# A change to a kernel

A Trainium2 kernel in Tile for eight cores. Each change is traced through the code before it is run; then its result is given, and at the end why.

## The inputs

From the reference program:

~~~python
kernel_name = 'mk_conv_preact_d2_conv_nhwc32_4b165c'
def setup_float32(seed: int = 0):
    np.random.seed(seed)
    _w = jnp.asarray
    def _rec_inputs():
        import jax
        import jax.numpy as jnp
        _gk = jax.random.key(0)
        x = -0.0002928 + 1 * jax.random.normal(jax.random.fold_in(_gk, 1), (16, 256, 32, 32), jnp.float32)
        return x
    x = _rec_inputs()
    def _L0_conv_setup():
        import jax, jax.numpy as jnp
        import numpy as np
        B, C, W, H = (16, 256, 32, 32)
        HEADS = 4
        key = jax.random.key(0)
        ks = jax.random.split(key, 9)
        d = C // HEADS
        return {'x': jax.random.normal(ks[0], (B, C, W, H), jnp.float32), 'Wq': jax.random.normal(ks[1], (C, C), jnp.float32) * 0.05, 'bq': jax.random.normal(ks[2], (C,), jnp.float32) * 0.05, 'Wk': jax.random.normal(ks[3], (C, C), jnp.float32) * 0.05, 'bk': jax.random.normal(ks[4], (C,), jnp.float32) * 0.05, 'Wv': jax.random.normal(ks[5], (C, C), jnp.float32) * 0.05, 'bv': jax.random.normal(ks[6], (C,), jnp.float32) * 0.05, 'rel_h': jax.random.normal(ks[7], (1, HEADS, d, 1, H), jnp.float32), 'rel_w': jax.random.normal(ks[8], (1, HEADS, d, W, 1), jnp.float32)}
    _L0_conv_all = _L0_conv_setup()
    _L0_conv_in = {k: v for k, v in _L0_conv_all.items() if k in ('Wq', 'bq', 'Wk', 'bk', 'Wv', 'bv', 'rel_h', 'rel_w', )}
    del _L0_conv_all
    def _L1_conv_setup():
        import jax, jax.numpy as jnp
        import numpy as np
        B, C, W, H = (16, 256, 32, 32)
        HEADS = 4
        key = jax.random.key(0)
        ks = jax.random.split(key, 9)
        d = C // HEADS
        return {'x': jax.random.normal(ks[0], (B, C, W, H), jnp.float32), 'Wq': jax.random.normal(ks[1], (C, C), jnp.float32) * 0.05, 'bq': jax.random.normal(ks[2], (C,), jnp.float32) * 0.05, 'Wk': jax.random.normal(ks[3], (C, C), jnp.float32) * 0.05, 'bk': jax.random.normal(ks[4], (C,), jnp.float32) * 0.05, 'Wv': jax.random.normal(ks[5], (C, C), jnp.float32) * 0.05, 'bv': jax.random.normal(ks[6], (C,), jnp.float32) * 0.05, 'rel_h': jax.random.normal(ks[7], (1, HEADS, d, 1, H), jnp.float32), 'rel_w': jax.random.normal(ks[8], (1, HEADS, d, W, 1), jnp.float32)}
    _L1_conv_all = _L1_conv_setup()
    _L1_conv_in = {k: v for k, v in _L1_conv_all.items() if k in ('Wq', 'bq', 'Wk', 'bk', 'Wv', 'bv', 'rel_h', 'rel_w', )}
    del _L1_conv_all
    return {
        "x": x,
        "L0_conv_Wq": _L0_conv_in["Wq"],
        "L0_conv_bq": _L0_conv_in["bq"],
        "L0_conv_Wk": _L0_conv_in["Wk"],
        "L0_conv_bk": _L0_conv_in["bk"],
        "L0_conv_Wv": _L0_conv_in["Wv"],
        "L0_conv_bv": _L0_conv_in["bv"],
        "L0_conv_rel_h": _L0_conv_in["rel_h"],
        "L0_conv_rel_w": _L0_conv_in["rel_w"],
        "L1_conv_Wq": _L1_conv_in["Wq"],
        "L1_conv_bq": _L1_conv_in["bq"],
        "L1_conv_Wk": _L1_conv_in["Wk"],
        "L1_conv_bk": _L1_conv_in["bk"],
        "L1_conv_Wv": _L1_conv_in["Wv"],
        "L1_conv_bv": _L1_conv_in["bv"],
        "L1_conv_rel_h": _L1_conv_in["rel_h"],
        "L1_conv_rel_w": _L1_conv_in["rel_w"],
    }
def setup_inputs():
    return {k: jnp.asarray(v).astype(jnp.bfloat16) for k, v in setup_float32(0).items()}
~~~

## The kernel

This version passes the check below. Parts that the changes do not touch are left out, as marked.

~~~python
import concourse.bass as bass
import concourse.tile as tile
from concourse import mybir
from concourse.libnrt import PhysicalAddress, get_dma_mask_from_physical, logical_to_physical_core_id
BF = mybir.dt.bfloat16
F32 = mybir.dt.float32
I32 = mybir.dt.int32
ALU = mybir.AluOpType
AF = mybir.ActivationFunctionType
AX = mybir.AxisListType
ET = mybir.EngineType
NB = 2
HEADS, D = 4, 64
N = 1024
CT = 2
GROUPS = 16
PARTS = ((0, 512), (512, 256), (768, 256))
N_ARMS = 256
EPS = 1e-5
RECIP_LO, RECIP_HI = 1e-34, 1e25
WV_NORM = 100.0
CHECKS = 16 * 8 + 4
LNAMES = ("L0_conv_", "L1_conv_")
def input_shard_spec():
    return {"x": (("core_a", "core_b", "hbm"), None, None, None)}
class Net:
    def __init__(self, tc, ins, outs, fast, tag):
        self.tc, self.nc, self.ins, self.outs = tc, tc.nc, ins, outs
        self.fast, self.tag = fast, tag
        self.xh, self.vt, self.x1, self.zt, self.pt, self.ot, self.av = {}, {}, {}, {}, {}, {}, {}
        self.outt, self.ab, self.sq, self.gtmp = {}, {}, {}, {}
    def pools(self, stack):
        tc, t = self.tc, self.tag
        e = stack.enter_context
        self.const = e(tc.tile_pool(name=t + "const", bufs=1))
        self.work = e(tc.tile_pool(name=t + "work", bufs=2))
        PS = bass.MemoryType.PSUM
        self.ps_s = e(tc.tile_pool(name=t + "pss", bufs=2, space=PS))
        self.ps_av = e(tc.tile_pool(name=t + "psav", bufs=2, space=PS))
        self.ps_m = e(tc.tile_pool(name=t + "psm", bufs=2, space=PS))
    def load(self):
        nc, ins, cp = self.nc, self.ins, self.const
        self.x = [cp.tile([128, CT, N], BF, name=f"x{b}") for b in range(NB)]
        xin = ins["x"].rearrange("b (k p) w h -> b p k (w h)", p=128)
        nc.sync.dma_start(out=self.x[0][:, 0, :], in_=xin[0, :, 0, :])
        nc.scalar.dma_start(out=self.x[0][:, 1, 0:512], in_=xin[0, :, 1, 0:512])
        nc.sync.dma_start(out=self.x[0][:, 1, 512:N], in_=xin[0, :, 1, 512:N])
        nc.scalar.preload_act_table_set("natural_log_exp_and_others")
        self.wn = {(l, w): cp.tile([128, CT, 256], BF, name=f"wn{l}{w}") for l in range(2) for w in "qkv"}
        self.bqk16 = cp.tile([128, 2, HEADS], BF, name="bqk16")
        self.bv16 = cp.tile([128, 2, CT], BF, name="bv16")
        self.b0 = cp.tile([96, 2, D], BF, name="b0")
        self.rh = cp.tile([64, 2, HEADS, 32], BF, name="rh")
        self.rw = cp.tile([64, 2, HEADS, 32], BF, name="rw")
        def weight(l, w, q):
            q.dma_start(out=self.wn[l, w][:], in_=ins[LNAMES[l] + "W" + w].rearrange("(k p) c -> p k c", p=128))
        def rels(l, q):
            q.dma_start(out=self.rh[:, l], in_=ins[LNAMES[l] + "rel_h"].rearrange("a e d b h -> d (a e) (b h)"))
            q.dma_start(out=self.rw[:, l], in_=ins[LNAMES[l] + "rel_w"].rearrange("a e d w b -> d (a e) (w b)"))
        def biases(l, q):
            L = LNAMES[l]
            with nc.allow_non_contiguous_dma(reason="bias columns"):
                q.dma_start(out=self.bqk16[0:64, l], in_=ins[L + "bq"].rearrange("(e d) -> d e", d=D))
                q.dma_start(out=self.bqk16[64:128, l], in_=ins[L + "bk"].rearrange("(e d) -> d e", d=D))
                q.dma_start(out=self.bv16[:, l], in_=ins[L + "bv"].rearrange("(k p) -> p k", p=128))
        weight(0, "q", nc.sync)
        weight(0, "k", nc.sync)
        rels(0, nc.sync)
        for i, w in enumerate("qk"):
            nc.sync.dma_start(out=self.b0[64:96, i], in_=ins[LNAMES[0] + "b" + w][0:D].unsqueeze(0).to_broadcast([32, D]))
        weight(0, "v", nc.sync)
        nc.sync.dma_start(out=self.x[1][:], in_=xin[1])
        for l in range(2):
            biases(l, nc.sync)
        rels(1, nc.sync)
        for w in "qkv":
            weight(1, w, nc.sync)
        self.busy = cp.tile([128, 512], BF, name="busy")
        self.ident = cp.tile([128, 128], BF, name="ident")
        self.ones = cp.tile([128, 128], F32, name="ones")
        self.ones16 = cp.tile([128, 128], BF, name="ones16")
        self.eps = cp.tile([128, 1], F32, name="eps")
        self.zero = cp.tile([128, GROUPS], F32, name="zero")
        self.half = cp.tile([128, GROUPS], F32, name="half")
        nc.gpsimd.memset(self.half[:], -0.5)
        nc.vector.memset(self.busy[:], 0.0)
        nc.vector.memset(self.ident[:], 0.0)
        nc.gpsimd.affine_select(out=self.ident[:], in_=self.ident[:], compare_op=ALU.not_equal, fill=1.0,
                                base=0, pattern=[[-1, 128]], channel_multiplier=1)
        nc.vector.memset(self.ones16[:], 1.0)
        nc.vector.memset(self.ones[:], 1.0)
        nc.vector.memset(self.eps[:], EPS)
        nc.vector.memset(self.zero[:], 0.0)
        self.bqk = [cp.tile([128, HEADS], F32, name=f"bqk{l}") for l in range(2)]
        self.bv = [cp.tile([128, CT], F32, name=f"bv{l}") for l in range(2)]
        self.R = cp.tile([128, CHECKS], F32, name="recips")
        self.wz = [cp.tile([128, CT, HEADS, 128], BF, name=f"wz{l}") for l in range(2)]
        self.wv = [cp.tile([128, CT, 256], BF, name=f"wv{l}") for l in range(2)]
        self.y = [[cp.tile([128, 32, 32], BF, name=f"y{l}{h}") for h in range(HEADS)] for l in range(2)]
        self.st = {}
    def bias_casts(self, l):
        nc = self.nc
        nc.gpsimd.tensor_copy(self.bqk[l][:], self.bqk16[:, l])
        nc.gpsimd.tensor_copy(self.bv[l][:], self.bv16[:, l])
    def first_head(self):
        nc, cp, wk, x = self.nc, self.const, self.work, self.x[0]
        self.onehot = cp.tile([96, 32], BF, name="onehot")
        oneg = cp.tile([128, GROUPS], F32, name="oneg")
        gmean = cp.tile([128, 4, GROUPS, 2], F32, name="gmean")
        eye32 = cp.tile([32, 32], F32, name="eye32")
        with nc.allow_low_precision("one-hot"):
            nc.vector.tensor_reduce(self.onehot[:], self.ident[0:96].rearrange("p (a h) -> p h a", a=4), axis=AX.X,
                                    op=ALU.add)
        nc.vector.tensor_reduce(oneg[:], self.ident[:].rearrange("p (a g t) -> p g a t", a=4, t=2), axis=AX.XY,
                                op=ALU.add)
        nc.vector.tensor_scalar(gmean[:], oneg[:].unsqueeze(1).unsqueeze(3).to_broadcast([128, 4, GROUPS, 2]),
                                1.0 / (2 * 32 * 256), None, op0=ALU.mult)
        nc.vector.tensor_copy(eye32[:], self.ident[0:32, 0:32])
        sums = self.ps_av.tile([128, 2, 32], F32, name="tsums", tag="av")
        s = wk.tile([128, 2], F32, name="tsum", tag="tsum")
        def add_up(i, src, k, cs=range(8)):
            for c in cs:
                nc.tensor.matmul(sums[:, i], src[:, c * 128:(c + 1) * 128], self.ones16[:, 0:32],
                                 start=i == 0 and k == 0 and c == 0, stop=k == CT - 1 and c == 7,
                                 skip_group_check=True)
        sq = [wk.tile([128, N], BF, name=f"sqb{k}", tag=f"sqb{k}", bufs=1) for k in range(CT)]
        for c in (slice(0, 512), slice(512, 768)):
            nc.scalar.activation(sq[0][:, c], x[:, 0, c], AF.Square)
        for k, c in ((0, slice(768, N)), (1, slice(0, 512)), (1, slice(512, N))):
            nc.vector.tensor_tensor(sq[k][:, c], x[:, k, c], x[:, k, c], op=ALU.mult)
        early = self.ps_av.tile([128, 512], F32, name="early", tag="av")
        def warm(ps, *widths):
            for n in widths:
                nc.tensor.matmul(ps[:, 0:n], self.busy[:, 0:128], self.busy[:, 0:n], start=True, stop=True)
        warm(early, 512, 512, 512, 512, 256)
        add_up(0, x[:, 0], 0)
        warm(early, 512)
        add_up(0, x[:, 1], 1, range(4))
        add_up(1, sq[0], 0, (6, 7, 0, 1, 2, 3))
# ... lines 140 to 143 left out
        nc.vector.tensor_copy(s[:], sums[:, :, 0])
        self.wtrans(0, "q", "s", (0,))
        self.wtrans(0, "k", "v", (0,))
        cps = self.ps_av.tile([128, 2], F32, name="cps", tag="av")
        nc.tensor.matmul(cps[:], gmean[:].rearrange("p a g t -> p (a g t)"), s[:], start=True, stop=True)
        wsp = self.ps_av.tile([64, 128], F32, name="wsp", tag="av")
        for k in range(CT):
            nc.tensor.matmul(wsp[:], self.ones16[:, 0:64], self.wz[0][:, k, 0, :], start=k == 0, stop=k == CT - 1)
        zps = []
        for hf in range(2):
            c = slice(hf * 512, hf * 512 + 512)
            zps.append(self.ps_s.tile([128, 512], F32, name=f"zps0{hf}", tag="s"))
            for k in range(CT):
                nc.tensor.matmul(zps[hf][:], self.wz[0][:, k, 0, :], x[:, k, c], start=k == 0, stop=False)
        evacs = self.wtrans(0, "q", "s", (1,), True) + self.wtrans(0, "k", "s", (1,), True)
        co = wk.tile([128, 8], F32, name="co", tag="co")
        nc.scalar.activation(co[:, 1:2], cps[:, 0:1], AF.Square)
        nc.vector.scalar_tensor_tensor(co[:, 2:3], cps[:, 1:2], co[:, 1:2], self.zero[:, 0:1], op0=ALU.subtract,
                                       op1=ALU.max)
        mean = wk.tile([128, 1], F32, name="mean", tag="mean")
        nc.vector.tensor_copy(mean[:], cps[:, 0:1])
        wsb = wk.tile([64, 128], F32, name="wsb", tag="wsb")
        fold = wk.tile([96, 128], BF, name="fold", tag="fold")
        nc.vector.tensor_scalar(wsb[:], wsp[:], mean[0:64], -1.0, op0=ALU.mult, op1=ALU.mult)
        nc.vector.tensor_copy(fold[0:64], wsb[:])
        nc.vector.tensor_tensor(fold[32:64], wsb[32:64], fold[32:64], op=ALU.subtract)
        nc.scalar.activation(co[:, 3:4], co[:, 2:3], AF.Ln, bias=self.eps[:])
        nc.scalar.activation(co[:, 5:6], co[:, 3:4], AF.Exp, scale=-0.5)
        nc.scalar.activation(co[:, 4:5], co[:, 3:4], AF.Exp, scale=0.5)
        diag = wk.tile([32, 2, 32], F32, name="diag", tag="diag")
        nc.scalar.activation(diag[:, 0], eye32[:], AF.Copy, scale=co[0:32, 5:6])
        nc.scalar.activation(fold[64:96], self.b0[64:96].rearrange("p a d -> p (a d)"), AF.Copy, scale=co[64:96, 4:5])
        nc.vector.scalar_tensor_tensor(co[:, 6:7], mean[:], -1.0, co[:, 5:6], op0=ALU.mult, op1=ALU.mult)
        ab = [cp.tile([128, 32], F32, name=f"ab0{i}") for i in range(2)]
        rps = [self.ps_av.tile([128, 32], F32, name=f"rps{i}", tag="av") for i in range(2)]
        nc.tensor.matmul(rps[0][:], self.ones[0:32], diag[:, 0], start=True, stop=True)
        nc.scalar.copy(ab[0][:], rps[0][:])
        nc.scalar.activation(diag[:, 1], eye32[:], AF.Copy, scale=co[0:32, 6:7])
        for f in evacs:
            f()
        self.zt[0] = wk.tile([128, N], BF, name="z", tag="z", bufs=3)
        z = self.zt[0]
        yf = self.y[0][0][64:128].rearrange("p w h -> p (w h)")
        v3 = "p (w h) -> p w h"
        for hf in range(2):
            nc.tensor.matmul(zps[hf][:], fold[:], self.onehot[:].unsqueeze(1).to_broadcast([96, 16, 32]), start=False,
                             stop=True)
        nc.tensor.matmul(rps[1][:], self.ones[0:32], diag[:, 1], start=True, stop=True)
        late = self.ps_av.tile([128, 512], F32, name="late", tag="av")
        warm(late, 512, 512)
        vevacs = self.wtrans(0, "v", "s", (0, 1), True)
        for hf in range(2):
            c = slice(hf * 512, hf * 512 + 512)
            nc.vector.tensor_tensor(z[:, c].rearrange(v3, h=32), zps[hf][:].rearrange(v3, h=32),
                                    ab[0][:].unsqueeze(1).to_broadcast([128, 16, 32]), op=ALU.mult)
            if hf == 0:
                nc.scalar.copy(ab[1][:], rps[1][:])
            (nc.scalar.copy if hf == 0 else nc.vector.tensor_copy)(yf[:, c], z[0:64, c])
        for f in vevacs:
            f()
        self.ab[0] = [ab[i][:].unsqueeze(1) for i in range(2)]
    def rel(self, l, h):
        shp = [64, 32, 32]
        self.nc.gpsimd.tensor_tensor(
            self.y[l][h][0:64], self.rh[:, l, h, :].unsqueeze(1).to_broadcast(shp),
            self.rw[:, l, h, :].unsqueeze(2).to_broadcast(shp), op=ALU.add)
    def wtrans(self, l, w, eng, kos=(0, 1), later=False):
        nc = self.nc
        evacs = []
        cp = nc.vector.tensor_copy if eng == "v" else nc.scalar.copy
        for ko in kos:
            ps = self.ps_m.tile([128, CT, 128], BF, name="wps", tag="m")
            for kc in range(CT):
                nc.tensor.transpose(ps[:, kc, :], self.wn[l, w][:, ko, kc * 128:(kc + 1) * 128], self.ident[:])
            if w == "v":
                dst, src = self.wv[l][:, :, ko * 128:(ko + 1) * 128], ps[:]
            else:
                o = 0 if w == "q" else 64
                dst, src = self.wz[l][:, :, 2 * ko:2 * ko + 2, o:o + 64], ps[:].rearrange("c k (e d) -> c k e d", d=D)
            evacs.append(lambda dst=dst, src=src: cp(dst, src))
            if not later:
                evacs.pop()()
        return evacs
    def gn_src(self, b, l):
        return self.x[b] if l == 0 else self.x1[b]
    def gn_square(self, b, l, k):
        x = self.gn_src(b, l)[:, k, :]
        sq = self.sq[b, k] = self.work.tile([128, N], F32, name="sq", tag="sq")
        self.nc.gpsimd.tensor_tensor(sq[:], x, x, op=ALU.mult)
    def gn_sums(self, b, l, k):
        nc, wk = self.nc, self.work
        x = self.gn_src(b, l)[:, k, :]
        if k == 0:
            self.st[b] = wk.tile([128, CT, 2, GROUPS], F32, name="st", tag="st")
        nc.vector.tensor_reduce(self.st[b][:, k, 0], x.rearrange("p (w g t) -> p g w t", g=GROUPS, t=2), axis=AX.XY,
                                op=ALU.add)
    def gn_squares(self, b, k):
        self.nc.vector.tensor_reduce(self.st[b][:, k, 1],
                                     self.sq[b, k][:].rearrange("p (w g t) -> p g w t", g=GROUPS, t=2), axis=AX.XY,
                                     op=ALU.add)
    def gn_both(self, b):
        pool, st = self.nc.gpsimd, self.st[b]
        both = self.work.tile([128, 2, GROUPS], F32, name="gboth", tag="gboth")
        self.both = [self.work.tile([128, 2, GROUPS], BF, name=f"gpair{i}", tag=f"gpair{i}") for i in range(2)]
        pool.tensor_tensor(both[:], st[:, 0], st[:, 1], op=ALU.add)
        pool.tensor_copy(self.both[0][:], both[:])
        pool.tensor_tensor(self.both[1][:], both[:], self.both[0][:], op=ALU.subtract)
    def gn_coef(self, b):
        nc, wk, st = self.nc, self.work, self.st[b]
        both = self.both
        ps = self.ps_m.tile([128, 2, GROUPS], F32, name="gnps", tag="m")
        for i in range(2):
            nc.tensor.matmul(ps[:], self.ones16[:], both[i][:], start=i == 0, stop=i == 1)
        m = wk.tile([128, 2, GROUPS], F32, name="gm", tag="gm")
        v = wk.tile([128, GROUPS], F32, name="gv", tag="gv")
        ab = wk.tile([128, 2, GROUPS], F32, name="gab", tag="gab")
        nc.vector.tensor_scalar(m[:], ps[:], 1.0 / (2 * 32 * 256), None, op0=ALU.mult)
        nc.vector.tensor_tensor(v[:], m[:, 0], m[:, 0], op=ALU.mult)
        nc.vector.tensor_tensor(v[:], m[:, 1], v[:], op=ALU.subtract)
        nc.vector.tensor_scalar(v[:], v[:], 0.0, EPS, op0=ALU.max, op1=ALU.add)
        self.gn = m, v, ab
    def gn_coef2(self, b):
        nc = self.nc
        m, v, ab = self.gn
        nc.gpsimd.tensor_tensor(ab[:, 0], v[:], self.half[:], op=ALU.pow)
        nc.gpsimd.tensor_tensor(ab[:, 1], m[:, 0], ab[:, 0], op=ALU.mult)
        nc.gpsimd.tensor_tensor(ab[:, 1], self.zero[:], ab[:, 1], op=ALU.subtract)
        self.ab[b] = [ab[:, i].unsqueeze(1).unsqueeze(3) for i in range(2)]
    def gn_apply(self, b, l, hf, parts=((0, 0), (0, 1), (1, 0), (1, 1)), sub=slice(0, 512)):
        nc, wk = self.nc, self.work
        x = self.gn_src(b, l)
        if hf == 0 and parts[0] == (0, 0) and sub.start == 0:
            self.xh[b] = wk.tile([128, CT, N], BF, name="xh", tag="xh", bufs=2)
        xh = self.xh[b]
        a, o = self.ab[b]
        if len(a.shape) == 4:
            view, shp = (lambda t: t.rearrange("p (w g t) -> p w g t", g=GROUPS, t=2)), [128, (sub.stop - sub.start) // 32, GROUPS, 2]
        else:
            view, shp = (lambda t: t.rearrange("p (w h) -> p w h", h=32)), [128, (sub.stop - sub.start) // 32, 32]
        c = slice(hf * 512 + sub.start, hf * 512 + sub.stop)
        for k, add in parts:
            e1 = nc.gpsimd if k else nc.vector
            if add:
                e1.tensor_tensor(view(xh[:, k, c]), view(self.gtmp[k][:, sub]), o.to_broadcast(shp), op=ALU.add)
            else:
                self.gtmp[k] = wk.tile([128, 512], F32, name="gtmp", tag=f"gtmp{k}", bufs=2)
                e1.tensor_tensor(view(self.gtmp[k][:, sub]), view(x[:, k, c]), a.to_broadcast(shp), op=ALU.mult)
    def projz(self, t, width=512):
        nc = self.nc
        b, l, h = self.unit(t)
        tiles = {}
        def step(half, c, k):
            if c == 0 and k == 0:
                if half == 0:
                    self.zt[t] = self.work.tile([128, N], BF, name="z", tag="z", bufs=3)
                tiles[half] = self.ps_m.tile([128, 512], F32, name="zps", tag="m")
            z, ps = self.zt[t], tiles[half]
            nc.tensor.matmul(ps[:, c:c + width], self.wz[l][:, k, h, :],
                             self.xh[b][:, k, half * 512 + c:half * 512 + c + width], start=k == 0, stop=k == CT - 1)
            if c + width == 512 and k == CT - 1:
                cols = slice(half * 512, half * 512 + 512)
                nc.vector.tensor_scalar(z[:, cols], ps[:], self.bqk[l][:, h:h + 1], None, op0=ALU.add)
                yf = self.y[l][h][64:128].rearrange("p w h -> p (w h)")
                nc.vector.tensor_copy(yf[:, cols], z[0:64, cols])
        return [lambda a=(half, c, k): step(*a) for half in range(2) for c in range(0, 512, width) for k in range(CT)]
    def projv(self, b, l):
        nc = self.nc
        tiles = {}
        def step(j):
            jp, i = j // 2, j % 2
            if j == 0:
                v = self.work.tile([128, 8, HEADS, D + 1], BF, name="vt", tag="vt", bufs=2)
                nc.gpsimd.memset(v[:, :, :, D:D + 1], 1.0)
                self.vt[b] = v
            if i == 0:
                tiles[jp] = self.ps_m.tile([128, 2, HEADS, D], F32, name="vps", tag="m")
            ps = tiles[jp]
            for k in range(CT):
                nc.tensor.matmul(ps[:, i].rearrange("p e d -> p (e d)"), self.xh[b][:, k, j * 128:(j + 1) * 128],
                                 self.wv[l][:, k, :], start=k == 0, stop=k == CT - 1)
            if i == 1:
                nc.vector.tensor_copy(self.vt[b][:, 2 * jp:2 * jp + 2, :, 0:D], ps[:])
        return [lambda j=j: step(j) for j in range(8)]
    def unit(self, t):
        b, l = ((0, 0), (1, 0), (0, 1), (1, 1))[t // 4]
        return b, l, t % 4
    def score(self, t, j):
        nc = self.nc
        b, l, h = self.unit(t)
        if j == 0:
            self.pt[t] = self.work.tile([128, 8, N], BF, name="pt", tag="pt", bufs=3)
        ps = self.ps_s.tile([128, N], F32, name="sps", tag="s")
        yf = self.y[l][h][:].rearrange("p w h -> p (w h)")
        for i in range(2):
            c = slice(i * 512, i * 512 + 512)
            nc.tensor.matmul(ps[:, c], self.zt[t][:, j * 128:(j + 1) * 128], yf[:, c], start=True, stop=True)
        nc.scalar.activation(self.pt[t][:, j], ps[:], AF.Exp)
    def score_last(self, t, s):
        nc = self.nc
        b, l, h = self.unit(t)
        if s == 0:
            self.pt[t] = self.work.tile([128, 8, N], BF, name="pt", tag="pt", bufs=3)
# ... lines 346 to 349 left out
        ps = self.ps_s.tile([128, blocks, w], F32, name="sps", tag="s")
        q = self.y[l][h][:].rearrange("p w h -> p (w h)")[:, c0:c0 + w]
        for i in range(blocks):
            nc.tensor.matmul(ps[:, i], self.zt[t][:, (j0 + i) * 128:(j0 + i + 1) * 128], q, start=True, stop=True)
        step = blocks // 2 if s == 7 else blocks
        for i in range(0, blocks, step):
            nc.scalar.activation(self.pt[t][:, j0 + i:j0 + i + step, c0:c0 + w], ps[:, i:i + step], AF.Exp)
    def score_safe(self, t, m):
        nc, wk = self.nc, self.work
        b, l, h = self.unit(t)
        if m == 0:
            self.pt[t] = wk.tile([128, 8, N], BF, name="pt", tag="pt", bufs=3)
        ps = self.ps_s.tile([128, N], F32, name="sps", tag="s")
        yf = self.y[l][h][:].rearrange("p w h -> p (w h)")
        for i in range(2):
            nc.tensor.matmul(ps[:, i * 512:(i + 1) * 512], yf[:, m * 128:(m + 1) * 128],
                             self.zt[t][:, i * 512:(i + 1) * 512], start=True, stop=True)
        mx = wk.tile([128, 1], F32, name="mx", tag="mx")
        nc.vector.tensor_reduce(mx[:], ps[:], axis=AX.X, op=ALU.max)
        nc.vector.tensor_scalar(mx[:], mx[:], -1.0, None, op0=ALU.mult)
        pr = wk.tile([128, N], BF, name="pr", tag="pr")
        nc.scalar.activation(pr[:], ps[:], AF.Exp, bias=mx[:])
        for q in range(2):
            tp = self.ps_m.tile([128, 4, 128], BF, name="ptp", tag="m")
# ... lines 374 to 377 left out
    def attnv(self, t, m, js=range(8)):
        nc = self.nc
        b, l, h = self.unit(t)
        if m % 4 == 0 and js[0] == 0:
            self.av[t] = self.ps_av.tile([128, 4, D + 1], F32, name="av", tag="av")
        av = self.av[t]
        for j in js:
            nc.tensor.matmul(av[:, m % 4, :], self.pt[t][:, j, m * 128:(m + 1) * 128], self.vt[b][:, j, h, :],
                             start=j == 0, stop=j == 7)
        if m % 4 == 3 and js[-1] == 7:
            self.normalize(t, m - 3, 4, av)
    def attnv_last(self, t, part, js):
# ... lines 390 to 393 left out
        if js[0] == 0:
            self.av[t, part] = self.ps_av.tile([128, n, D + 1], F32, name="av", tag="av")
        av = self.av[t, part]
# ... lines 397 to 403 left out
    def normalize(self, t, m0, n, av):
        nc = self.nc
        if t % 2 == 0 and m0 == 0:
            self.ot[t // 2] = self.work.tile([128, 8, 128], BF, name="o", tag="o", bufs=3)
        o = self.ot[t // 2]
        r = self.R[:, t * 8 + m0:t * 8 + m0 + n]
        nc.vector.reciprocal(r, av[:, :, D])
        c0 = (t % 2) * D
        nc.vector.tensor_tensor(o[:, m0:m0 + n, c0:c0 + D], av[:, :, 0:D], r.unsqueeze(2).to_broadcast([128, n, D]),
                                op=ALU.mult)
    def finish(self, t, half, rows=slice(0, 128), cols=None, split=False):
# ... lines 415 to 419 left out
        tiles = []
        def step(q):
            if q == 0:
                tiles.append(self.ps_m.tile([128, width], BF, name="fps", tag="m"))
            ps = tiles[0]
            for i in range(q * width // 256, (q + 1) * width // 256):
                nc.tensor.transpose(ps[0:rows.stop, i * 128:(i + 1) * 128],
                                    self.ot[t // 2][:, cols.start // 128 + i, 0:rows.stop], self.ident[:])
            if q == 1 and not split:
                evac()
        def evac():
            ps = tiles[0]
            if l == 0:
                if k == 0 and half == 0:
                    self.x1[b] = self.work.tile([128, CT, N], F32, name="x1", tag="x1", bufs=2)
                base, o = self.x[b], self.x1[b][:, k, cols]
            else:
                if half == 0 and rows.start == 0:
                    self.outt[b, k] = self.work.tile([128, N], BF, name="outt", tag="outt", bufs=4)
                base, o = self.x1[b], self.outt[b, k][rows, cols]
            nc.vector.scalar_tensor_tensor(o, ps[rows], self.bv[l][rows, k:k + 1], base[rows, k, cols], op0=ALU.add,
                                           op1=ALU.add)
        return [lambda q=q: step(q) for q in range(2)] + ([evac] if split else [])
    def value_norms(self):
        nc = self.nc
        for l in range(2):
            r = self.R[:, 128 + 2 * l:130 + 2 * l]
            nc.vector.tensor_reduce(r, self.wn[l, "v"][:], axis=AX.X, op=ALU.add, apply_absolute_value=True)
            nc.vector.tensor_scalar(r, r, RECIP_HI / WV_NORM, 1.0, op0=ALU.mult, op1=ALU.add)
    def count_good(self, i, lo, hi):
        nc, wk = self.nc, self.work
        eng = nc.gpsimd if i else nc.vector
        if i == 0:
            self.good = wk.tile([128, 1], BF, name="good", tag="good")
        g = wk.tile([128, hi - lo], BF, name="inwin", tag=f"inwin{i}")
        eng.tensor_scalar(g[:], self.R[:, lo:hi], RECIP_LO, None, op0=ALU.is_ge)
        if i:
            h = wk.tile([128, hi - lo], BF, name="below", tag="below")
            eng.tensor_scalar(h[:], self.R[:, lo:hi], RECIP_HI, None, op0=ALU.is_le)
            self.good2 = [g, h]
        else:
            eng.scalar_tensor_tensor(g[:], self.R[:, lo:hi], RECIP_HI, g[:], op0=ALU.is_le, op1=ALU.mult)
            with nc.allow_low_precision("counts up to 120"):
                eng.tensor_reduce(self.good[:], g[:], axis=AX.X, op=ALU.add)
FULL = slice(0, 128)
def schedule(net, ship, flag, done):
    fill = {}
    def at(t, j, f):
        fill.setdefault((t, j), []).append(f)
    halves = iter([(t, m, js) for t in range(13) for m in range(8) for js in (range(4), range(4, 8))])
    fewer = {(1, 2), (1, 3), (5, 4), (5, 5), (9, 2), (9, 3), (9, 4), (9, 5)}
    more = {(1, 5), (2, 6), (7, 0), (7, 1), (10, 6), (10, 7), (11, 0), (11, 1)}
    for g in range(10, 114):
        s = divmod(g, 8)
        for _ in range(2 - (s in fewer) + (s in more)):
            at(*s, lambda a=next(halves): net.attnv(*a))
    for m, j in enumerate((2, 3, 3, 4, 4, 5, 5, 6)):
        at(14, j, lambda m=m: net.attnv(13, m))
    for m, j in enumerate((1, 1, 1, 1, 2, 2, 3, 3)):
        at(15, j, lambda m=m: net.attnv(14, m))
    at(15, 2, lambda: send_half(0))
    at(15, 5, lambda: send_half(1))
    at(15, 7, lambda: send_last(0))
    for part, j0, slot in ((0, 0, 4), (0, 4, 5), (1, 0, 7), (1, 4, 7), (2, 0, 8)):
        at(15, slot, lambda part=part, j0=j0: net.attnv_last(15, part, range(j0, j0 + 4)))
    for k in range(CT):
        at(0, 2 + 3 * k, lambda k=k: net.gn_square(1, 0, k))
        at(1, 3 * k, lambda k=k: net.gn_sums(1, 0, k))
        at(1, 2 + 3 * k, lambda k=k: net.gn_squares(1, k))
    at(1, 7, lambda: net.gn_both(1))
    at(2, 1, lambda: net.gn_coef(1))
    at(2, 1, lambda: net.gn_coef2(1))
    for hf in range(2):
        at(2, 6 + hf, lambda hf=hf: net.gn_apply(1, 0, hf))
    for h in range(HEADS):
        at(3, 2 * h, lambda h=h: net.rel(1, h))
    for h in range(2, HEADS):
        at(0, 2 * h, lambda h=h: net.rel(0, h))
    at(0, 2, lambda: net.gn_apply(0, 0, 1, ((0, 0), (0, 1))))
    for i, w in enumerate("qkv"):
        for ko in range(2):
            at(*((0, 7), (1, 0), (1, 4), (2, 7), (6, 6), (6, 7))[2 * i + ko], lambda w=w, ko=ko: net.wtrans(1, w, "v", (ko,)))
    def spread(t, slots, steps):
        for j, f in zip(slots, steps):
            at(t + j // 8, j % 8, f)
    for t in range(16):
        b, l, h = net.unit(t)
        if h == 0:
            spread(t, (1, 1, 2, 2, 5, 5, 6, 6) if t == 0 else (0, 0, 2, 2, 4, 4, 6, 6), net.projv(b, l))
        if t + 1 < 16:
            if t == 0:
                spread(t, (3, 3, 4, 4), net.projz(t + 1))
            elif h == 0:
                spread(t, (1, 3, 5, 5), net.projz(t + 1))
            elif h == 2:
                spread(t - 1, range(7, 15) if t == 14 else range(6, 14), net.projz(t + 1, 256))
            elif h == 3:
                spread(t, (3, 4, 5, 6) if t > 3 else (1, 4, 5, 6), net.projz(t + 1))
            else:
                spread(t, (0, 1, 4, 5) if t in (5, 9) else (0, 1, 2, 3), net.projz(t + 1))
        if t % 2 == 1 and t < 12:
            k = h // 2
            steps = net.finish(t, 0) + net.finish(t, 1)
            if l == 0 and h == 3:
                spread(t + 2, (2, 2, 3, 3), steps)
                done_at = 3
            else:
                done_at = 6 if t == 11 else 7
                spread(t + 2, (3, 4, 5, 6) if t == 11 else (2, 3, 7, 7), steps)
            if l == 1:
                at(t + 2, done_at, lambda b=b, k=k: ship(net, b, k, FULL, slice(0, N)))
            else:
                spread(t + 2, (done_at + 1, done_at + 1, done_at + (4 if h == 3 else 8)),
                       [lambda b=b, k=k: net.gn_square(b, 1, k), lambda b=b, k=k: net.gn_sums(b, 1, k),
                        lambda b=b, k=k: net.gn_squares(b, k)])
                if h == 3:
                    at(t + 3, 1, lambda b=b: net.gn_both(b))
                    at(t + 3, 3, lambda b=b: net.gn_coef(b))
                    at(t + 3, 3, lambda b=b: net.gn_coef2(b))
                    for hf in range(2):
                        at(t + 3 + hf, (7 if t == 7 else 6) if hf == 0 else 1, lambda b=b, hf=hf: net.gn_apply(b, 1, hf))
    def send_head(t, hf):
        rows = slice(64 * (t % 2), 64 * (t % 2) + 64)
        for f in net.finish(t, hf, rows):
            f()
        if hf == 1:
            ship(net, 1, 0, rows, slice(0, N))
    def send_half(hf):
        for f in net.finish(14, hf, slice(0, 64)):
            f()
        ship(net, 1, 1, slice(0, 64), slice(512 * hf, 512 * hf + 512))
    def last_part(part):
        c0, w = PARTS[part]
        return slice(64, 128), slice(c0, c0 + w)
    def send_last(part):
        for f in net.finish(15, 0, *last_part(part)):
            f()
        ship(net, 1, 1, *last_part(part))
    for t, slots in ((12, (1, 3)), (13, (7, 8))):
        for hf in range(2):
            at(14 + slots[hf] // 8, slots[hf] % 8, lambda t=t, hf=hf: send_head(t, hf))
    at(13, 0, net.value_norms)
    at(15, 4, lambda: net.count_good(0, 0, 120))
    net.load()
    with net.tc.manual_schedule(engines={ET.PE, ET.Activation, ET.DVE, ET.Pool, ET.SP}):
        net.rel(0, 0)
        net.first_head()
        for c in (0, 256):
            net.gn_apply(0, 0, 0, ((0, 0), (0, 1)), slice(c, c + 256))
        net.gn_apply(0, 0, 0, ((1, 0), (1, 1)))
        net.bias_casts(0)
        net.gn_apply(0, 0, 1, ((1, 0), (1, 1)))
        net.bias_casts(1)
        net.rel(0, 1)
        for t in range(16):
            for j in range(9):
                if j < 8:
                    (net.score_last if t == 15 else net.score)(t, j)
                for f in fill.get((t, j), []):
                    f()
        *turn, evac = net.finish(15, 0, *last_part(1), split=True)
        net.attnv_last(15, 2, (4, 5))
        net.attnv_last(15, 2, (6, 7))
# ... lines 583 to 592 left out
def schedule_safe(net, ship):
    net.load()
    for l in range(2):
        net.bias_casts(l)
        for w in "qkv":
            net.wtrans(l, w, "v")
        for h in range(HEADS):
            net.rel(l, h)
    for t in range(16):
# ... lines 602 to 625 left out
SHIPS = 9
def kernel_body(tc, ins, outs):
# ... lines 628 to 630 left out
    dram = nc.dram_tensor("recv", [2, 8, 128, N], BF)
    groups = [list(range(8))]
    outv = out.rearrange("(r b) (k p) w h -> r b k p (w h)", b=NB, p=128)
    def arms(engines):
        for arm in tc.SwitchCoreId(engines, n=N_ARMS):
            rank = arm.logical % 8
            node = arm.node_id_4 & 1
            dst = logical_to_physical_core_id(arm.logical - rank, node, trn_type="TRN2")
            yield arm, rank, dst
    def fast(passed):
        with ExitStack() as stack:
            keep = stack.enter_context(tc.tile_pool(name="keep", bufs=1))
            late = [keep.tile([128, 8, N // 4 if i > 1 else N], BF, name=f"late{i}") for i in range(4)]
            counts = keep.tile([1, CHECKS - 119], F32, name="counts")
            flag = keep.tile([1, 1], F32, name="flag")
            flags = keep.tile([1, 8, 1], F32, name="flags")
# ... lines 647 to 656 left out
                def land(r):
                    return dram[i, r] if i < 2 else late[i - 5][rows, r] if i > 6 else late[k][rows, r, cols]
# ... lines 659 to 679 left out
            def send_flag(net):
                n = CHECKS - 120
                ps = net.ps_av.tile([1, 1 + n], F32, name="cnt", tag="av")
                nc.tensor.matmul(ps[:, 0:1], net.ones16[:, 0:1], net.good[:], start=True, stop=True)
                for i in range(2):
                    nc.tensor.matmul(ps[:, 1:1 + n], net.ones16[:, 0:1], net.good2[i][:], start=i == 0, stop=i == 1)
                nc.scalar.activation(counts[:], ps[:], AF.Copy, accum_out=flag[:])
                nc.scalar.dma_start(out=outv[0, 1, 1, 64:128, 512:N], in_=net.outt[1, 1][64:128, 512:N])
                cc.remote_dma_broadcast_einops(flags[:], flag[:], remote_sem=cc.sems[9], repeat="R p f -> S p R f",
                                                local_sem=cc.sems[10])
            def done(net):
                cc.wait_inc(cc.sems[9], 16, acquire=[flags[:]])
                with nc.allow_low_precision("counts"):
                    nc.vector.tensor_reduce(passed[:], flags[:], axis=AX.XY, op=ALU.add)
                flag_inc = nc.gpsimd.remote_dma_broadcast_local_sem_inc
                for arm, rank, dst in arms([ET.Pool]):
                    mine = SHIPS * get_dma_mask_from_physical(arm.pa.phys, dst).bit_count() if rank else 0
                    cc.wait_inc(cc.sems[10], mine + flag_inc, block_collective=True,
                                acquire_for_writing=[flag[:]] + [net.outt[b, k][:] for b in range(NB) for k in range(CT)])
            schedule(net, ship, send_flag, done)
    def safe():
        with ExitStack() as stack:
            keep = stack.enter_context(tc.tile_pool(name="skeep", bufs=1))
            every = [keep.tile([128, 8, N], BF, name=f"every{i}") for i in range(2)]
# ... lines 704 to 706 left out
            def ship(net, b, k):
                buf = every[count[0] % 2]
                count[0] += 1
                with tc.collective(replica_groups=groups, shared_outs=[buf[:]], sems=1) as cc:
                    cc.remote_dma_broadcast_einops(buf[:], net.outt[b, k][:], remote_sem=cc.sems[0],
                                                   repeat="R p f -> S p R f")
                    cc.wait_inc(cc.sems[0], 16, acquire=[buf[:]])
                nc.sync.dma_start(out=outv[:, b, k].rearrange("r p n -> p r n"), in_=buf[:])
            schedule_safe(net, ship)
    with tc.tile_pool(name="verdict", bufs=1) as vp:
        passed = vp.tile([1, 1], I32, name="passed")
# ... lines 718 to 721 left out
def kernel(tc, ins, outs):
    kernel_body(tc, ins, outs)
~~~

## The check

Each version is built for the chip and then run in the instruction-level simulator with its race detector on. The run must end, and the outputs must be finite and agree with the reference within bounds. A version can fail by a data race, a semaphore race, a deadlock, NaN or inf, wrong values, a read of memory that it has not written, or a refusal by the build. The simulator fills memory that was never written with NaN and refuses most reads of bytes that still belong to an earlier tile. Tile gives a tile its slot at its first write; tiles of one tag take their slots in the order in which the code first writes them, while other ready work may be reordered; a deadlock over slots is found when the kernel is built.

## Change 1, to the kernel above

~~~diff
--- before.py
+++ after.py
@@ -63,12 +63,12 @@
                 q.dma_start(out=self.bqk16[0:64, l], in_=ins[L + "bq"].rearrange("(e d) -> d e", d=D))
                 q.dma_start(out=self.bqk16[64:128, l], in_=ins[L + "bk"].rearrange("(e d) -> d e", d=D))
                 q.dma_start(out=self.bv16[:, l], in_=ins[L + "bv"].rearrange("(k p) -> p k", p=128))
+        weight(0, "v", nc.scalar)
         weight(0, "q", nc.sync)
         weight(0, "k", nc.sync)
         rels(0, nc.sync)
         for i, w in enumerate("qk"):
             nc.sync.dma_start(out=self.b0[64:96, i], in_=ins[LNAMES[0] + "b" + w][0:D].unsqueeze(0).to_broadcast([32, D]))
-        weight(0, "v", nc.sync)
         nc.sync.dma_start(out=self.x[1][:], in_=xin[1])
         for l in range(2):
             biases(l, nc.sync)
@@ -116,6 +116,8 @@
         nc.vector.tensor_scalar(gmean[:], oneg[:].unsqueeze(1).unsqueeze(3).to_broadcast([128, 4, GROUPS, 2]),
                                 1.0 / (2 * 32 * 256), None, op0=ALU.mult)
         nc.vector.tensor_copy(eye32[:], self.ident[0:32, 0:32])
+        hot = cp.tile([64, 4, 32], BF, name="hot")
+        nc.vector.tensor_copy(hot[:], self.onehot[0:64].unsqueeze(1).to_broadcast([64, 4, 32]))
         sums = self.ps_av.tile([128, 2, 32], F32, name="tsums", tag="av")
         s = wk.tile([128, 2], F32, name="tsum", tag="tsum")
         def add_up(i, src, k, cs=range(8)):
@@ -146,26 +148,38 @@
         self.wtrans(0, "k", "v", (0,))
         cps = self.ps_av.tile([128, 2], F32, name="cps", tag="av")
         nc.tensor.matmul(cps[:], gmean[:].rearrange("p a g t -> p (a g t)"), s[:], start=True, stop=True)
+        (vevac,) = self.wtrans(0, "v", "s", (0,), True)
         wsp = self.ps_av.tile([64, 128], F32, name="wsp", tag="av")
         for k in range(CT):
             nc.tensor.matmul(wsp[:], self.ones16[:, 0:64], self.wz[0][:, k, 0, :], start=k == 0, stop=k == CT - 1)
-        zps = []
+        ztile = [self.ps_s.tile([128, 2, 512], F32, name=f"zps0{hf}", tag="s") for hf in range(2)]
+        zps = [ztile[hf][:, 0] for hf in range(2)]
+        rps = [ztile[1][:, 1, 0:32], ztile[1][:, 1, 32:64]]
+        wvp = ztile[0][0:64, 1, 0:128]
         for hf in range(2):
             c = slice(hf * 512, hf * 512 + 512)
-            zps.append(self.ps_s.tile([128, 512], F32, name=f"zps0{hf}", tag="s"))
             for k in range(CT):
-                nc.tensor.matmul(zps[hf][:], self.wz[0][:, k, 0, :], x[:, k, c], start=k == 0, stop=False)
-        evacs = self.wtrans(0, "q", "s", (1,), True) + self.wtrans(0, "k", "s", (1,), True)
+                nc.tensor.matmul(zps[hf], self.wz[0][:, k, 0, :], x[:, k, c], start=k == 0, stop=False)
         co = wk.tile([128, 8], F32, name="co", tag="co")
         nc.scalar.activation(co[:, 1:2], cps[:, 0:1], AF.Square)
         nc.vector.scalar_tensor_tensor(co[:, 2:3], cps[:, 1:2], co[:, 1:2], self.zero[:, 0:1], op0=ALU.subtract,
                                        op1=ALU.max)
-        mean = wk.tile([128, 1], F32, name="mean", tag="mean")
-        nc.vector.tensor_copy(mean[:], cps[:, 0:1])
+        vevac()
+        nmean = wk.tile([128, 1], F32, name="nmean", tag="nmean")
+        nc.vector.tensor_scalar(nmean[:], cps[:, 0:1], -1.0, None, op0=ALU.mult)
         wsb = wk.tile([64, 128], F32, name="wsb", tag="wsb")
         fold = wk.tile([96, 128], BF, name="fold", tag="fold")
-        nc.vector.tensor_scalar(wsb[:], wsp[:], mean[0:64], -1.0, op0=ALU.mult, op1=ALU.mult)
+        nc.vector.tensor_scalar(wsb[:], wsp[:], nmean[0:64], None, op0=ALU.mult)
         nc.vector.tensor_copy(fold[0:64], wsb[:])
+        for k in range(CT):
+            nc.tensor.matmul(wvp, self.ones16[:, 0:64], self.wv[0][:, k, 0:128], start=k == 0, stop=k == CT - 1)
+        vps = [self.ps_av.tile([128, 4, 128], F32, name=f"vps0{q}", tag="av") for q in range(2)]
+        def raw_v(*js):
+            for j in js:
+                for k in range(CT):
+                    nc.tensor.matmul(vps[j // 4][:, j % 4], x[:, k, j * 128:(j + 1) * 128], self.wv[0][:, k, 0:128],
+                                     start=j % 4 == 0 and k == 0, stop=False, skip_group_check=True)
+        raw_v(0, 1, 2, 3)
         nc.vector.tensor_tensor(fold[32:64], wsb[32:64], fold[32:64], op=ALU.subtract)
         nc.scalar.activation(co[:, 3:4], co[:, 2:3], AF.Ln, bias=self.eps[:])
         nc.scalar.activation(co[:, 5:6], co[:, 3:4], AF.Exp, scale=-0.5)
@@ -173,34 +187,40 @@
         diag = wk.tile([32, 2, 32], F32, name="diag", tag="diag")
         nc.scalar.activation(diag[:, 0], eye32[:], AF.Copy, scale=co[0:32, 5:6])
         nc.scalar.activation(fold[64:96], self.b0[64:96].rearrange("p a d -> p (a d)"), AF.Copy, scale=co[64:96, 4:5])
-        nc.vector.scalar_tensor_tensor(co[:, 6:7], mean[:], -1.0, co[:, 5:6], op0=ALU.mult, op1=ALU.mult)
+        foldv = wk.tile([64, 128], BF, name="foldv", tag="foldv")
+        nc.scalar.activation(foldv[:], wvp, AF.Copy, scale=nmean[0:64])
+        nc.vector.tensor_tensor(co[:, 6:7], nmean[:], co[:, 5:6], op=ALU.mult)
+        nc.vector.scalar_tensor_tensor(foldv[32:64], wvp[32:64], nmean[32:64], foldv[32:64], op0=ALU.mult,
+                                       op1=ALU.subtract)
         ab = [cp.tile([128, 32], F32, name=f"ab0{i}") for i in range(2)]
-        rps = [self.ps_av.tile([128, 32], F32, name=f"rps{i}", tag="av") for i in range(2)]
-        nc.tensor.matmul(rps[0][:], self.ones[0:32], diag[:, 0], start=True, stop=True)
-        nc.scalar.copy(ab[0][:], rps[0][:])
+        nc.tensor.matmul(rps[0], self.ones[0:32], diag[:, 0], start=True, stop=True)
+        nc.scalar.copy(ab[0][:], rps[0])
         nc.scalar.activation(diag[:, 1], eye32[:], AF.Copy, scale=co[0:32, 6:7])
-        for f in evacs:
-            f()
         self.zt[0] = wk.tile([128, N], BF, name="z", tag="z", bufs=3)
         z = self.zt[0]
         yf = self.y[0][0][64:128].rearrange("p w h -> p (w h)")
         v3 = "p (w h) -> p w h"
         for hf in range(2):
-            nc.tensor.matmul(zps[hf][:], fold[:], self.onehot[:].unsqueeze(1).to_broadcast([96, 16, 32]), start=False,
+            nc.tensor.matmul(zps[hf], fold[:], self.onehot[:].unsqueeze(1).to_broadcast([96, 16, 32]), start=False,
                              stop=True)
-        nc.tensor.matmul(rps[1][:], self.ones[0:32], diag[:, 1], start=True, stop=True)
-        late = self.ps_av.tile([128, 512], F32, name="late", tag="av")
-        warm(late, 512, 512)
-        vevacs = self.wtrans(0, "v", "s", (0, 1), True)
+        nc.tensor.matmul(rps[1], self.ones[0:32], diag[:, 1], start=True, stop=True)
+        raw_v(4, 5, 6, 7)
+        for q in range(2):
+            nc.tensor.matmul(vps[q][:], hot[:].rearrange("p a h -> p (a h)"), foldv[:].unsqueeze(1).to_broadcast([64, 4, 128]), start=False, stop=True,
+                             skip_group_check=True)
+        evacs = self.wtrans(0, "q", "s", (1,), True) + self.wtrans(0, "k", "s", (1,), True)
         for hf in range(2):
             c = slice(hf * 512, hf * 512 + 512)
-            nc.vector.tensor_tensor(z[:, c].rearrange(v3, h=32), zps[hf][:].rearrange(v3, h=32),
+            nc.vector.tensor_tensor(z[:, c].rearrange(v3, h=32), zps[hf].rearrange(v3, h=32),
                                     ab[0][:].unsqueeze(1).to_broadcast([128, 16, 32]), op=ALU.mult)
             if hf == 0:
-                nc.scalar.copy(ab[1][:], rps[1][:])
+                nc.scalar.copy(ab[1][:], rps[1])
             (nc.scalar.copy if hf == 0 else nc.vector.tensor_copy)(yf[:, c], z[0:64, c])
-        for f in vevacs:
+        for f in evacs:
             f()
+        self.first_v = [lambda q=q: nc.vector.tensor_scalar(
+            self.vt[0][:, 4 * q:4 * q + 4, 0:2, 0:D], vps[q][:].rearrange("p j (e d) -> p j e d", d=D), co[:, 5:6], None,
+            op0=ALU.mult) for q in range(2)]
         self.ab[0] = [ab[i][:].unsqueeze(1) for i in range(2)]
     def rel(self, l, h):
         shp = [64, 32, 32]
@@ -306,15 +326,16 @@
                 yf = self.y[l][h][64:128].rearrange("p w h -> p (w h)")
                 nc.vector.tensor_copy(yf[:, cols], z[0:64, cols])
         return [lambda a=(half, c, k): step(*a) for half in range(2) for c in range(0, 512, width) for k in range(CT)]
+    def value_tile(self, b):
+        v = self.vt[b] = self.work.tile([128, 8, HEADS, D + 1], BF, name="vt", tag="vt", bufs=2)
+        self.nc.gpsimd.memset(v[:, :, :, D:D + 1], 1.0)
     def projv(self, b, l):
         nc = self.nc
         tiles = {}
         def step(j):
             jp, i = j // 2, j % 2
             if j == 0:
-                v = self.work.tile([128, 8, HEADS, D + 1], BF, name="vt", tag="vt", bufs=2)
-                nc.gpsimd.memset(v[:, :, :, D:D + 1], 1.0)
-                self.vt[b] = v
+                self.value_tile(b)
             if i == 0:
                 tiles[jp] = self.ps_m.tile([128, 2, HEADS, D], F32, name="vps", tag="m")
             ps = tiles[jp]
@@ -323,6 +344,20 @@
                                  self.wv[l][:, k, :], start=k == 0, stop=k == CT - 1)
             if i == 1:
                 nc.vector.tensor_copy(self.vt[b][:, 2 * jp:2 * jp + 2, :, 0:D], ps[:])
+        return [lambda j=j: step(j) for j in range(8)]
+    def projv_pair(self, b, l, e0):
+        nc = self.nc
+        tiles = {}
+        def step(j):
+            q, i = j // 4, j % 4
+            if i == 0:
+                tiles[q] = self.ps_m.tile([128, 4, 2, D], F32, name="vps", tag="m")
+            ps = tiles[q]
+            for k in range(CT):
+                nc.tensor.matmul(ps[:, i].rearrange("p e d -> p (e d)"), self.xh[b][:, k, j * 128:(j + 1) * 128],
+                                 self.wv[l][:, k, e0 * D:e0 * D + 128], start=k == 0, stop=k == CT - 1)
+            if i == 3:
+                nc.vector.tensor_copy(self.vt[b][:, 4 * q:4 * q + 4, e0:e0 + 2, 0:D], ps[:])
         return [lambda j=j: step(j) for j in range(8)]
     def unit(self, t):
         b, l = ((0, 0), (1, 0), (0, 1), (1, 1))[t // 4]
@@ -489,8 +524,6 @@
     at(1, 7, lambda: net.gn_both(1))
     at(2, 1, lambda: net.gn_coef(1))
     at(2, 1, lambda: net.gn_coef2(1))
-    for hf in range(2):
-        at(2, 6 + hf, lambda hf=hf: net.gn_apply(1, 0, hf))
     for h in range(HEADS):
         at(3, 2 * h, lambda h=h: net.rel(1, h))
     for h in range(2, HEADS):
@@ -499,13 +532,20 @@
     for i, w in enumerate("qkv"):
         for ko in range(2):
             at(*((0, 7), (1, 0), (1, 4), (2, 7), (6, 6), (6, 7))[2 * i + ko], lambda w=w, ko=ko: net.wtrans(1, w, "v", (ko,)))
+    for hf in range(2):
+        at(2, 6 + hf, lambda hf=hf: net.gn_apply(1, 0, hf))
     def spread(t, slots, steps):
         for j, f in zip(slots, steps):
             at(t + j // 8, j % 8, f)
     for t in range(16):
         b, l, h = net.unit(t)
         if h == 0:
-            spread(t, (1, 1, 2, 2, 5, 5, 6, 6) if t == 0 else (0, 0, 2, 2, 4, 4, 6, 6), net.projv(b, l))
+            if t == 0:
+                at(0, 1, lambda: net.wtrans(0, "v", "v", (1,)))
+                spread(0, (2, 3), [lambda q=q: net.first_v[q]() for q in range(2)])
+                spread(t, (5, 5, 5, 5, 6, 6, 6, 6), net.projv_pair(b, l, 2))
+            else:
+                spread(t, (0, 0, 2, 2, 4, 4, 6, 6), net.projv(b, l))
         if t + 1 < 16:
             if t == 0:
                 spread(t, (3, 3, 4, 4), net.projz(t + 1))
@@ -562,6 +602,7 @@
     at(15, 4, lambda: net.count_good(0, 0, 120))
     net.load()
     with net.tc.manual_schedule(engines={ET.PE, ET.Activation, ET.DVE, ET.Pool, ET.SP}):
+        net.value_tile(0)
         net.rel(0, 0)
         net.first_head()
         for c in (0, 256):
~~~

### Trace

1. The hunks, in order.
 - `load`: `weight(0, "v", ...)` moves to the scalar queue and goes earlier.
 - `first_head`: new const tile `hot` [64, 4, 32].
 - `first_head`: `wtrans(0, "v", "s", (0,), True)` takes a tag "m" slot. `ztile` holds two [128, 2, 512] tiles, tag "s", with `zps`, `rps` and `wvp` as views. `mean` becomes `nmean`. `vps` is two new tag "av" tiles, written by `raw_v`.
 - `first_head`: `foldv` is new; `rps` and `late` leave tag "av"; the q/k ko=1 transposes go later; `self.first_v` closures are added.
 - `value_tile` and `projv_pair` are new; `projv` calls the former.
 - `schedule`: `gn_apply(1, 0, hf)` is registered later; t = 0 values come from `first_v` (heads 0, 1) and `projv_pair` (heads 2, 3); `value_tile(0)` goes first.

2. Weight move. `self.wn[0, "v"]` is still written whole by one DMA under the same name. Its first reader is now the ko=0 transpose in `first_head`, which Tile orders behind that DMA. Order between the two issuing queues is not needed.

3. PSUM size. A "s" tile of `score` is [128, 1024] F32, 4 KiB, two banks; `ztile` is 2*512*4 = 4096 bytes, the same. Two "s", two "av" and two "m" slots give 4+2+2 = 8 banks, as many as exist. `zps[hf]` fills the first bank of its tile. `wvp` lies in the second bank of `ztile[0]`, both `rps` in the second bank of `ztile[1]`.

4. Can a start flag destroy an open sum? The Trainium skill states that a first matmul clears the bits of its whole 2 KiB bank in the written quadrants. `zps` stays open from the x products until the `fold` product, but `wvp` and `rps` start in other banks. `rps[1]` starts in the bank of `rps[0]`, whose sum is already complete; only bits change, not data. The ScalarE copy of `rps[0]` and that later TensorE write share a bank of one tensor, a pair Tile orders. Closed.

5. `raw_v` bits. For j=0, k=0 `start` is true and clears the bank; k=1 adds. For j=1, k=0 it is false on columns 128 to 255, whose bits are clear, so it overwrites, and k=1 adds. The same holds to j=3. j=4 starts `vps[1]`, and j=7, k=1 is its last raw product. The `hot` product then has start=False over all 512 columns, every bit set, so it adds. The output [128, 4, 128] equals the moving shape [64, 4, 128]; the stationary is [64, 128]. Legal.

6. Is the algebra right? `onehot[p, h]` is 1 where p % 32 == h, so `hot` column m picks rows m % 32 and 32 + m % 32. `wvp` has the column sums of `wv[0]`, columns 0 to 127, in every row. ScalarE writes `foldv` = bf16(-mean*sum). DVE then replaces rows 32 to 63 by (`wvp` * `nmean`) minus that rounding, the residual. The pick adds high part and residual. Pixel j*128+m has h = m % 32, and `gmean` gives partition m the mean of that h, since its columns repeat over four blocks of 32. `first_v` multiplies by `co[:, 5:6]`, exp(-0.5 ln(var+eps)), one value per pixel partition. The result is rstd*(Wx - mean*sum), the normalised projection. `co[:, 6:7]` = nmean*rstd keeps the old sign, and `wsb` = wsp*nmean is the old mean times -1. Values agree.

7. Operands. The residual instruction has one PSUM input, and its SBUF operands all start at partition 32. The `co[:, 6:7]` inputs both start at 0. GpSimd gets only the SBUF memset. No illegal operand.

8. Tag "av" order: `early`, `tsums`, `cps`, `wsp`, `vps00`, `vps01`, apart from the left-out lines 140 to 143. `vps00` needs the `cps` slot, whose readers are the Square, the DVE variance and `nmean`; all need only earlier TensorE work. `vps01` needs `wsp`, read by the `wsb` instruction. Both slots are freed by `first_v` at (0, 2) and (0, 3); the next "av" tile is attention at g=10, slot (1, 2). No cycle.

9. Tag "m": q0, k0 evacuated at once, v0 in the q0 slot, q1 in the k0 slot, k1 in the v0 slot after `vevac`. `vevac` on ScalarE follows only the Square, which needs `cps`; the TensorE `wvp` product then waits for `vevac`. q1 and k1 come after all vps products and are evacuated at the end of `first_head`. At (0, 1) v1 is transposed and evacuated by DVE, `projz(1)` uses slots 3 and 4, `projv_pair` opens and closes one tile at 5 and one at 6. No tile stays open past two others.

10. ScalarE against TensorE: ScalarE does diag 0, `fold`, then `foldv`, which needs `wvp`, issued ahead of `raw_v(0, 1, 2, 3)`. TensorE meets `rps[0]` after that and needs diag 0, which is earlier on ScalarE. The `hot` product needs `foldv` and its DVE residual, neither of which waits on TensorE work behind it. No cycle.

11. Is `vt[0]` whole before it is read? `value_tile(0)` writes column D. `first_v` q=0,1 writes chunks 0 to 3 and 4 to 7 of heads 0 and 1, with shape [128, 4, 2, 64] on both sides. `projv_pair` step 3 writes chunks 0 to 3 of heads 2 and 3, step 7 chunks 4 to 7, from `wv[0]` columns 128 to 255 written at (0, 1). Its `xh[0]` second half is finished for k=0 at (0, 2) and for k=1 before the loop. The first `attnv` is at (1, 2). All 65 columns are written. `projv` still makes its own tile for later units.

12. Are wz heads 2 and 3 still in time? The evacuations end `first_head`; `projz(2)` comes in unit 1. The `gn_apply(1, 0, hf)` move changes only order within slots (2, 6) and (2, 7); its readers are in unit 3 and later.

13. Space, per partition. Large work tags: pt 49152, z 6144, xh 8192, vt 8320, sq 8192, sqb 4096, x1 16384, outt 8192, o 6144, gtmp 8192, sum 123008. Const is about 41950, `late` 40960, small tiles and padding about 5000: near 210900 before the change. The change adds `hot` 256 and `foldv` 2*256, with `nmean` replacing `mean`: about 211700. Usable is about 208 KiB, 212992. It fits, narrowly, and the left-out lines could hold small tiles.

14. Weighing. No fault was found in order, bits, slots or algebra. The riskiest access is the accumulation of `hot` onto `vps`, closed by `start=j % 4 == 0 and k == 0` with one bank per tile. The narrow space sum and unseen lines are the remaining doubt. The forecast is a pass.

Verdict before the run: it passes the check (chance of passing: 85 in 100).

### Result

The version passed the check.

## Why change 1 passed

A near version read memory that it had not written, or went out of bounds:

~~~text
concourse.bass_interp.WorkerFailure: Worker process crashed during simulation: 1 (exit code 1), 2 (exit code 1), 3 (exit code 1), 4 (exit code 1), 5 (exit code 1), 6 (exit code 1), 7 (exit code 1), 8 (exit code 1)
Worker 1 raised RuntimeError: Attempt to read data for sbuf tensor wv0_186 (id: 41) accessed memory that's uninitialized
(The other workers' errors are in this exception's `raised`, and on stderr.)
~~~

From that version to this one:

~~~diff
--- before.py
+++ after.py
@@ -161,13 +161,4 @@
             for k in range(CT):
                 nc.tensor.matmul(zps[hf], self.wz[0][:, k, 0, :], x[:, k, c], start=k == 0, stop=False)
-        for k in range(CT):
-            nc.tensor.matmul(wvp, self.ones16[:, 0:64], self.wv[0][:, k, 0:128], start=k == 0, stop=k == CT - 1)
-        vps = [self.ps_av.tile([128, 4, 128], F32, name=f"vps0{q}", tag="av") for q in range(2)]
-        def raw_v(*js):
-            for j in js:
-                for k in range(CT):
-                    nc.tensor.matmul(vps[j // 4][:, j % 4], x[:, k, j * 128:(j + 1) * 128], self.wv[0][:, k, 0:128],
-                                     start=j % 4 == 0 and k == 0, stop=False, skip_group_check=True)
-        raw_v(0, 1, 2, 3)
         co = wk.tile([128, 8], F32, name="co", tag="co")
         nc.scalar.activation(co[:, 1:2], cps[:, 0:1], AF.Square)
@@ -181,4 +172,13 @@
         nc.vector.tensor_scalar(wsb[:], wsp[:], nmean[0:64], None, op0=ALU.mult)
         nc.vector.tensor_copy(fold[0:64], wsb[:])
+        for k in range(CT):
+            nc.tensor.matmul(wvp, self.ones16[:, 0:64], self.wv[0][:, k, 0:128], start=k == 0, stop=k == CT - 1)
+        vps = [self.ps_av.tile([128, 4, 128], F32, name=f"vps0{q}", tag="av") for q in range(2)]
+        def raw_v(*js):
+            for j in js:
+                for k in range(CT):
+                    nc.tensor.matmul(vps[j // 4][:, j % 4], x[:, k, j * 128:(j + 1) * 128], self.wv[0][:, k, 0:128],
+                                     start=j % 4 == 0 and k == 0, stop=False, skip_group_check=True)
+        raw_v(0, 1, 2, 3)
         nc.vector.tensor_tensor(fold[32:64], wsb[32:64], fold[32:64], op=ALU.subtract)
         nc.scalar.activation(co[:, 3:4], co[:, 2:3], AF.Ln, bias=self.eps[:])
~~~

The change could most easily have broken at the first read of `self.wv[0]`. `self.wtrans(0, "v", "s", (0,), True)` only transposes; with `later` true its copy into `wv[0][:, :, 0:128]` waits inside the returned lambda until `vevac()` is called. In the passing version `vevac()` comes before the `wvp` matmuls and `raw_v(0, 1, 2, 3)`, so the writer of those columns is already traced and TensorE is made to wait for it.

The near version issued the same matmuls right after the `zps` products, ahead of the `co` lines and so ahead of `vevac()`. Its run stopped with "Attempt to read data for sbuf tensor wv0_186 ... accessed memory that's uninitialized". The rule comes from the code and that message: a dependency reaches back only to writes already traced, so a read placed before its writer gets unwritten bytes.

The other half is safe too: `wtrans(0, "v", "v", (1,))` at (0, 1) evacuates at once, and `projv_pair` reads columns 128 to 255 from slot (0, 5). The open sums hold because `start=j % 4 == 0 and k == 0` clears each `vps` bank once, before anything accumulates there.

On a chip. No chip run of this version is shown, and a pass in the simulator leaves that open.

The trace in hindsight. The forecast was right. Step 9 carries the deciding fact, "the TensorE `wvp` product then waits for `vevac`", but as a slot and cycle argument; no step checks that `vevac()` precedes the first read of `wv[0]`, and step 14 names the `vps` sum as riskiest instead. Step 11 makes that check only for columns 128 to 255.

One detail of step 6 is wrong: `gmean` does not give partition m the mean of its h alone. `oneg` is built with t=2 and the factor is 1.0 / (2 * 32 * 256), so it is the mean of the pair of h values that form one group; the algebra holds with that mean. In step 5 the output and the moving operand agree in their free sizes only, 4 by 128, not in partitions. Step 8's slot (1, 2) is right by `divmod(10, 8)`, and step 13's list does add up to 123008.

Step 13's rough total rested on partly left-out lines; the build settles that it fits. Step 8 set lines 140 to 143 aside.

To carry over. When a copy is deferred through a returned closure, check that its call stands in the code before the first read of its destination, since the tool orders a read only behind writes already traced.
